# Token convolution, two attention blocks, FP8 feed-forward and expert routing

A Trainium2 kernel in raw Bass, and a series of changes to it. Each change is traced through the code, then its result is given.

The kernel carries `B` = 16 batch indices through two halves: `f` (token convolution, attention, feed-forward) and `g` (distance attention, expert mixing and routing). `FIRST` runs once for index 0, a hardware loop of 15 turns runs `BOTH`, in which the `f` stages work on index `it + 1` and the `g` stages on index `it`, and `SECOND` finishes the last index. Each engine walks the same stage order through `segments` and does its own part of each stage. `Signal` semaphores order producers and consumers of SBUF buffers, with thresholds that grow by `per * by` for each index. Three `Banks` objects hand eight PSUM banks out, each in a fixed rotation: `take` makes the tensor engine wait for the previous reader, and `read` makes a reader wait for the bank's fill count.

## The inputs

The reference program's inputs, by name, type and shape:

~~~text
x: float32 [16, 250, 256]
L0_tok_Wv: float32 [256, 256]
L0_tok_bv: float32 [256]
L0_tok_Wo: float32 [256, 256]
L0_tok_bo: float32 [256]
L0_tok_decay_w: float32 [32]
L0_attn_Wq: float32 [256, 256]
L0_attn_bq: float32 [256]
L0_attn_Wk: float32 [256, 256]
L0_attn_bk: float32 [256]
L0_attn_Wv: float32 [256, 256]
L0_attn_bv: float32 [256]
L0_attn_Wp: float32 [256, 256]
L0_attn_bp: float32 [256]
L0_ffn_w1: float32 [1024, 256]
L0_ffn_b1: float32 [1024]
L0_ffn_w2: float32 [256, 1024]
L0_ffn_b2: float32 [256]
L1_attn_wq: float32 [256, 256]
L1_attn_bq: float32 [256]
L1_attn_wk: float32 [256, 256]
L1_attn_bk: float32 [256]
L1_attn_wv: float32 [256, 256]
L1_attn_bv: float32 [256]
L1_attn_wo: float32 [256, 256]
L1_attn_bo: float32 [256]
L1_ffn_w_gate: float32 [256, 8]
L1_ffn_w_expert: float32 [256, 256]
L1_ffn_b_expert: float32 [256]
~~~

## The kernel

This version passes the check below. Parts that the changes do not touch are left out, as marked.

~~~python
from contextlib import ExitStack
import concourse.bass as bass
from concourse import mybir
ALU = mybir.AluOpType
ACT = mybir.ActivationFunctionType
AX = mybir.AxisListType
F32 = mybir.dt.float32
F16 = mybir.dt.float16
BF16 = mybir.dt.bfloat16
F8 = mybir.dt.float8e4
P = 128
B = 16
TIN = 250
T = TIN + 1
TP = 256
T1 = T - P
D = 256
NH = 16
HD = D // NH
HPH = P // HD
HID = 4 * D
NE = 8
TAPS = 32
CAP = 100.0
EPS = 1e-5
GUARD = 1e-12
ROWM = 3 * HD
MSCALE = 256.0
NSCALE = 16.0
BIG = 60000.0
NEG = -1e30
FIRST = ["tok_s", "tok_h", "f_t", "f_qkv", "f_a0", "f_a1", "f_a2", "f_a3", "f_m",
         "f_b0", "f_b1", "f_b2", "f_b3", "f_b4", "f_n", "f_o", "f_t2", "ff_a0", "ff_a1", "ff_a2",
         "ff_a3", "ff_b"]
SECOND = ["g_t", "g_qkv", "g_sq", "g_a0", "g_a1", "g_a2", "g_a3", "g_m", "g_b0", "g_b1", "g_b2",
          "g_b3", "g_b4", "g_b5", "g_b6", "g_b7", "g_b8", "g_b9", "g_n", "g_o", "g_t2", "moe", "route"]
BOTH = ["g_t", "tok_s", "g_qkv", "tok_h", "g_sq", "f_t", "f_qkv", "g_a0", "f_a0", "g_a1", "f_a1",
        "g_a2", "f_a2", "g_a3", "f_a3", "g_m", "f_m", "g_b0", "f_b0", "g_b1", "f_b1", "g_b2",
        "f_b2", "g_b3", "f_b3", "g_b4", "f_b4", "g_b5", "f_n", "g_b6", "f_o", "g_b7", "f_t2",
        "g_b8", "ff_a0", "g_b9", "ff_a1", "g_n", "ff_a2", "g_o", "ff_a3", "g_t2", "moe",
        "ff_b", "route"]
assert sorted(BOTH) == sorted(FIRST + SECOND)
GENERAL = {"tok_s": 1, "tok_h": 1, "f_t": 1, "f_qkv": 3, "f_m": 1, "f_n": 3, "f_o": 1, "f_t2": 1,
           "ff_a0": 1, "ff_a1": 1, "ff_a2": 1, "ff_a3": 1, "ff_b": 1,
           "g_t": 1, "g_qkv": 3, "g_sq": 1, "g_m": 1, "g_n": 3, "g_o": 1, "g_t2": 1, "moe": 2,
           "route": 1}
SCORES = {**{f"f_a{g}": 3 for g in range(4)}, **{f"f_b{g}": 4 for g in range(4)},
          **{f"g_a{g}": 4 for g in range(4)}, **{f"g_b{g}": 2 for g in range(8)}}
VALUES = {**{f"f_b{g}": 1 for g in range(1, 5)}, **{f"g_b{g}": 1 for g in (3, 5, 7, 9)}}
class Count:
    def __init__(self, const, per=0, turn=None):
        self.const, self.per, self.turn = const, per, turn
    def plus(self, n):
        return Count(self.const + n, self.per, self.turn)
    def wait(self, eng, sem):
        if self.per == 0:
            if self.const > 0:
                eng.wait_ge(sem, self.const)
        else:
            eng.wait_ge(sem, self.turn * self.per + self.const)
class Signal:
    def __init__(self, sem, per, by=1):
        self.sem, self.per, self.by = sem, per, by
    def inc(self, ins):
        return ins.then_inc(self.sem, self.by)
    def wait(self, eng, b, n=None):
        n = self.per if n is None else n
        Count(b.const * self.per * self.by + n * self.by, b.per * self.per * self.by, b.turn).wait(eng, self.sem)
    def wait_before(self, eng, b):
        self.wait(eng, b, 0)
class Banks:
    def __init__(self, tiles, full, uses):
        self.tiles, self.full, self.readers = tiles, full, {}
        self.place, self.users = {}, {}
        for seg, order in (("first", FIRST), ("loop", BOTH), ("last", SECOND)):
            users = self.users[seg] = [[] for _ in tiles]
            turns = [(stage, k) for stage in order for k in range(uses.get(stage, 0))]
            for at, turn in enumerate(turns):
                self.place[seg, turn] = (at % len(tiles), len(users[at % len(tiles)]))
                users[at % len(tiles)].append(turn)
    def take(self, pe, seg, stage, k, it):
        i, n = self.place[seg, (stage, k)]
        if n > 0:
            before = self.users[seg][i][n - 1]
            signal, count = self.readers[before]
            signal.wait(pe, sequence(seg, before[0], it), count)
        elif seg != "first":
            before = self.users["loop"][i][-1]
            signal, _ = self.readers[before]
            last = sequence("loop", before[0], it).plus(-1)
            signal.wait(pe, last if seg == "loop" else Count(last.const + B - 1))
            if seg == "loop":
                self.readers[self.users["first"][i][-1]][0].wait(pe, Count(0, 1, it))
        return self.tiles[i], self.full[i]
    def read(self, eng, seg, stage, k, it):
        i, n = self.place[seg, (stage, k)]
        first, loop = len(self.users["first"][i]), len(self.users["loop"][i])
        turns = {"first": Count(n + 1), "loop": Count(first + n + 1, loop, it),
                 "last": Count(first + (B - 1) * loop + n + 1)}[seg]
        turns.wait(eng, self.full[i])
        return self.tiles[i]
def sequence(seg, stage, it):
    if seg == "first":
        return Count(0)
    if seg == "last":
        return Count(B - 1)
    return Count(0, 1, it) if stage in SECOND else Count(1, 1, it)
def build(nc, x, conv, wts, out):
    with ExitStack() as ctx:
        def sb(name, shape, dt=F32):
            return ctx.enter_context(nc.sbuf_tensor(name, shape, dt))
        def sem(name):
            return ctx.enter_context(nc.semaphore(name))
        def signal(name, per, by=1):
            return Signal(sem(name), per, by)
        banks = [ctx.enter_context(nc.psum_tensor(f"bank{i}", [P, 512], F32)) for i in range(8)]
        gen = Banks(banks[0:3], [sem(f"general_full{i}") for i in range(3)], GENERAL)
        sco = Banks(banks[3:7], [sem(f"scores_full{i}") for i in range(4)], SCORES)
        val = Banks(banks[7:8], [sem("values_full")], VALUES)
        wc = sb("wc", [P, 2, D])
        toep = sb("toep", [P, 2, TP])
        wf = {n: sb(f"wf_{n}", [P, 2, D]) for n in "qkvo"}
        wg = {n: sb(f"wg_{n}", [P, 2, D]) for n in "qkvo"}
        w1 = sb("w1", [P, 2, HID])
        w2 = sb("w2", [P, HID // P, D], F8)
        weg = sb("weg", [P, 2, D + NE])
        row = {n: sb(f"row_{n}", [P, D]) for n in ("bo", "fv", "fo", "b2", "gv", "go", "be")}
        hbias, b2q = sb("hbias", [P, D]), sb("b2q", [P, D], F16)
        col = sb("col", [P, 10])
        colk = sb("colk", [P, 4])
        col1 = sb("col1", [P, HID // P])
        bvb = sb("bvb", [P, 2, P])
        dw, dws = sb("dw", [P, TAPS]), sb("dws", [P, 1])
        zeros = sb("zeros", [P, P])
        ident, identb = sb("ident", [P, P]), sb("identb", [P, P], BF16)
        mask_q, mask_k = sb("mask_q", [P, P], BF16), sb("mask_k", [P, P], BF16)
        tri, ones = sb("tri", [P, P], BF16), sb("ones", [P, P], BF16)
        heads_of = sb("heads_of", [P, 2, NH])
        iota_e, rank_e = sb("iota_e", [P, 2, NE], mybir.dt.int32), sb("rank_e", [P, 2, NE])
        lead = sb("lead", [1, 5, TP], F16)
        epsc = sb("epsc", [P, 1])
        class Half:
            def __init__(self, h):
                self.h = sb(h + "_h", [P, 2, D])
                self.hb = sb(h + "_hb", [P, 2, D])
                self.y = sb(h + "_y", [P, 2, D])
                self.yt = sb(h + "_yt", [P, 2, TP])
                self.y2 = sb(h + "_y2", [P, 2, D])
                self.yt2 = sb(h + "_yt2", [P, 2, TP])
                self.parts = {n: sb(f"{h}_{n}", [P, 2, TP], F16) for n in ("qh", "ql", "kh", "kl")}
                self.Q = sb(h + "_Q", [P, NH, TP], F16)
                self.K = sb(h + "_K", [P, NH, TP], F16)
                self.V = sb(h + "_V", [P, 2, NH, 32])
                self.ext = sb(h + "_ext", [P, 2, NH])
                self.pv = sb(h + "_pv", [P, 4, TP])
                self.o = sb(h + "_o", [P, 2, D])
                self.ot = sb(h + "_ot", [P, 2, TP])
                self.rs = sb(h + "_rs", [P, 2, NH])
                self.st = sb(h + "_st", [P, 2, 6])
                self.mv = sb(h + "_mv", [P, 2, 2])
                self.ln = sb(h + "_ln", [P, 3, 2])
        f, g = Half("f"), Half("g")
        NPR = 8
# ... lines 164 to 185 left out
        near_d = nc.dram_tensor("near_scratch", (NH, TP), F16, kind="Internal").ap()
        loaded = sem("loaded")
        made = sem("made")
        pre_pe, pre_dve, pre_act = sem("pre_pe"), sem("pre_dve"), sem("pre_act")
        rows_set = sem("rows_set")
        x_in = signal("x_in", 2, 16)
        s_sT = signal("sT_ready", 1)
        out_done = signal("out_done", 2, 16)
        class Sig:
            def __init__(self, h, ln):
                self.h = signal(h + "_h_ready", 1)
                self.ln = signal(h + "_ln", 7)
                self.lna = signal(h + "_ln_act", 2)
                self.yt = signal(h + "_yt_ready", 1)
                self.high = signal(h + "_high", 4)
                self.rest = signal(h + "_rest", 4)
                self.v = signal(h + "_v_ready", 1)
                self.hb = signal(h + "_hb_ready", 1)
                self.pv = signal(h + "_pv_ready", 4)
                self.rs = signal(h + "_rs_ready", 2)
                self.o = signal(h + "_o_ready", 2)
                self.ot = signal(h + "_ot_ready", 1)
                self.h2 = signal(h + "_h2_ready", 1)
                self.ln2 = signal(h + "_ln2", 7)
                self.lna2 = signal(h + "_ln2_act", 2)
                self.yt2 = signal(h + "_yt2_ready", 1)
                self.pr = signal(h + "_probs", NH if h == "f" else NH // 2)
# ... lines 213 to 222 left out
        g_ext = signal("g_ext", NH)
        g_guard = signal("g_guarded", 1)
        g_ln = signal("g_near", 2)
        g_n16 = signal("g_near16", 1)
        g_nd = signal("g_near_out", 1, 16)
        g_nb = signal("g_near_in", 1, 16)
        g_cl = signal("g_clamped", NH)
        g_log = signal("g_log", NH // 2)
        g_dist = signal("g_dist", NH // 2)
        g_shift = signal("g_shifted", NH)
        m_z = signal("z_ready", 4)
        m_ex = signal("m_exp", 1)
        m_r = signal("routing", 13)
        m_out = signal("result", 2)
        gen.readers = {
            ("tok_s", 0): (s_sT, 1), ("tok_h", 0): (sf.h, 1), ("f_t", 0): (sf.yt, 1), ("g_t", 0): (sg.yt, 1),
            ("f_m", 0): (f_nm, 1), ("g_m", 0): (g_n16, 1), ("f_o", 0): (sf.h2, 1), ("g_o", 0): (sg.h2, 1),
            ("f_t2", 0): (sf.yt2, 1), ("g_t2", 0): (sg.yt2, 1), ("ff_b", 0): (f_h2b, 1), ("g_sq", 0): (g_nl, 1),
            ("moe", 0): (m_z, 2), ("moe", 1): (m_z, 4), ("route", 0): (m_r, 10),
            **{(f"ff_a{k}", 0): (f_hid, 2 * k + 2) for k in range(4)},
            **{(h + "_qkv", k): (s.rest, 2 * k + 2) for h, s in (("f", sf), ("g", sg)) for k in range(2)},
            ("f_qkv", 2): (sf.v, 1), ("g_qkv", 2): (sg.v, 1),
            **{(h + "_n", k): (s.o, k + 1) for h, s in (("f", sf), ("g", sg)) for k in range(2)},
            ("f_n", 2): (sf.ot, 1), ("g_n", 2): (sg.ot, 1)}
        sco.readers = {
            **{(f"f_a{n}", k): (f_ext, 3 * n + k + 1) for n in range(4) for k in range(3)},
            **{(f"f_b{n}", k): (sf.pr, 4 * n + k + 1) for n in range(4) for k in range(4)},
            **{(f"g_a{n}", k): (g_ext, 4 * n + k + 1) for n in range(4) for k in range(4)},
            **{(f"g_b{n}", k): (g_cl, 2 * n + k + 1) for n in range(8) for k in range(2)}}
        val.readers = {**{(f"f_b{n}", 0): (sf.pv, n) for n in range(1, 5)},
                       **{(f"g_b{n}", 0): (sg.pv, (n - 1) // 2) for n in (3, 5, 7, 9)}}
        MADE = 25
        settles = sem("settles")
        def settled(eng):
            eng.sem_inc(settles, 1)
        NLOAD = 2 + 8 + 2 + 2 + 2 + 7 + 5 + 2
        block = ctx.enter_context(nc.Block())
        def segments(eng):
            for stage in FIRST:
                yield "first", stage, sequence("first", stage, None), None
            with eng.Fori(0, B - 1) as it:
                for stage in BOTH:
                    yield "loop", stage, sequence("loop", stage, it), it
            for stage in SECOND:
                yield "last", stage, sequence("last", stage, None), None
        def index(b):
            return b.const if b.per == 0 else b.turn + b.const
        @block.sync
        def _(sp):
            def halves(w):
                return w.rearrange("(k p) n -> p k n", p=P)
            def load(dst, src):
                sp.dma_start(dst, src).then_inc(loaded, 16)
            load(wvt, halves(wts["tok_Wv"]))
            load(wot, halves(wts["tok_WoT"]))
            for n in "qkvo":
                load(wf[n][:], halves(wts["f_" + n]))
                load(wg[n][:], halves(wts["g_" + n]))
            load(toep[:, 0, :], conv[0:P, :])
            load(toep[0:TIN - P, 1, :], conv[P:TIN, :])
            load(w1[:], halves(wts["w1T"]))
            load(w2raw, wts["w2T"].rearrange("(k p) n -> p k n", p=P))
            load(weg[:, :, 0:D], halves(wts["we"]))
            load(weg[:, :, D:], halves(wts["wgate"]))
            for n in row:
                load(row[n][:], bass.AP(wts["b_" + n].tensor, 0, [[0, P], [1, D]]))
            for i, n in enumerate(("cf_q", "cf_k", "cg_q", "cg_k", "c_tok")):
                load(col[:, 2 * i:2 * i + 2], wts[n])
            load(col1[:], wts["c_b1"])
            load(dw[:], bass.AP(wts["decay"].tensor, 0, [[0, P], [1, TAPS]]))
            sp.wait_ge(made, MADE)
            def lead_row(n):
                return bass.AP(lead[:].tensor, n * TP, [[5 * TP, 1], [0, NH], [1, TP]])
            for dst, at, src in ((f.Q, ROWM, 3), (f.K, ROWM, 1), (f.K, ROWM + 1, 0), (g.Q, ROWM + 2, 2),
                                 (g.Q, ROWM + 3, 2), (g.K, ROWM, 2), (g.K, ROWM + 1, 2)):
                sp.dma_start(dst[at:at + 1, :, :], lead_row(src))\
                  .then_inc(rows_set, 16)
            def stack(half, sig, b, count):
                for n in range(2):
                    hs = slice(n * HPH, (n + 1) * HPH)
                    sig.high.wait(sp, b, 1 + n)
                    settled(sp)
                    for at in (0, HD):
                        count.inc(sp.dma_start(half.Q[at:at + HD, hs, :], half.parts["qh"][:, n, :]))
                    sig.high.wait(sp, b, 3 + n)
                    settled(sp)
                    for at in (0, 2 * HD):
                        count.inc(sp.dma_start(half.K[at:at + HD, hs, :], half.parts["kh"][:, n, :]))
                for n in range(2):
                    hs = slice(n * HPH, (n + 1) * HPH)
                    sig.rest.wait(sp, b, 1 + n)
                    settled(sp)
                    count.inc(sp.dma_start(half.Q[2 * HD:3 * HD, hs, :], half.parts["ql"][:, n, :]))
                    sig.rest.wait(sp, b, 3 + n)
                    settled(sp)
                    count.inc(sp.dma_start(half.K[HD:2 * HD, hs, :], half.parts["kl"][:, n, :]))
            for seg, stage, b, it in segments(sp):
                i = index(b)
                if stage == "tok_s":
                    if seg == "loop":
                        sf.h.wait(sp, b, 0)
                        settled(sp)
                    x_in.inc(sp.dma_start(xs[:, 0, :], x[bass.ds(i, 1), 0:P, :].rearrange("o p d -> (o p) d")))
                    x_in.inc(sp.dma_start(xs[0:TIN - P, 1, :], x[bass.ds(i, 1), P:TIN, :].rearrange("o p d -> (o p) d")))
                if stage == "f_qkv":
                    sf.pv.wait(sp, b, 0)
                    settled(sp)
                    stack(f, sf, b, f_stack)
                    f_stack.inc(sp.dma_start(f.Q[ROWM + 1:ROWM + 2, :, :], lead_row(4)))
                if stage == "f_m":
                    f_nm.wait(sp, b)
                    settled(sp)
                    f_ext.wait(sp, b)
                    settled(sp)
                    f_row.inc(sp.dma_start(f.Q[ROWM + 1:ROWM + 2, :, :], nm[:, :]))
                if stage == "g_qkv":
                    sg.pv.wait(sp, b, 0)
                    settled(sp)
                    stack(g, sg, b, g_stack)
                if stage == "g_sq":
                    g_nh.wait(sp, b)
                    settled(sp)
                    g_nl.wait(sp, b)
                    settled(sp)
                    for n, part in enumerate((nh_, nl_)):
                        g_stack.inc(sp.dma_start(g.Q[ROWM + n:ROWM + n + 1, :, :], part[:, 0, :]))
                        g_stack.inc(sp.dma_start(g.K[ROWM + 2 + n:ROWM + 3 + n, :, :], part[:, 1, :]))
                if stage == "g_m":
                    g_n16.wait(sp, b)
                    settled(sp)
                    g_nb.wait(sp, b, 0)
                    settled(sp)
                    g_nd.inc(sp.dma_start(near_d, near16[:, :]))
                    g_nd.wait(sp, b)
                    settled(sp)
                    g_shift.wait(sp, b, 0)
                    settled(sp)
                    g_nb.inc(sp.dma_start(nearb[:], bass.AP(near_d.tensor, 0, [[0, P], [TP, NH], [1, TP]])))
                if stage == "route":
                    m_out.wait(sp, b, 1)
                    settled(sp)
                    out_done.inc(sp.dma_start(out[bass.ds(i, 1), 0:P, :].rearrange("o p d -> (o p) d"), res[:, 0, :]))
                    m_out.wait(sp, b, 2)
                    settled(sp)
                    out_done.inc(sp.dma_start(out[bass.ds(i, 1), P:T, :].rearrange("o p d -> (o p) d"), res[0:T1, 1, :]))
            out_done.wait(sp, Count(B - 1))
        @block.gpsimd
        def _(po):
            n = 0
            def step(ins):
                nonlocal n
                n += 1
                ins.then_inc(made, 1)
            def settle():
                po.wait_ge(made, n)
            for t in (f.Q, f.K, g.Q, g.K, zeros, ident, identb, mask_q, mask_k, heads_of, lead, epsc):
                step(po.memset(t[:], EPS if t is epsc else 0.0))
            step(po.memset(tri[:], 1.0))
            step(po.memset(ones[:], 1.0))
            settle()
            for t in (ident, identb):
                step(po.affine_select(out=t[:], in_=t[:], compare_op=ALU.not_equal, fill=1.0, base=0,
                                      pattern=[[-1, P]], channel_multiplier=1))
            step(po.affine_select(out=mask_q[:], in_=mask_q[:], compare_op=ALU.is_ge, fill=NEG, base=0,
                                  pattern=[[-1, P]], channel_multiplier=1))
            step(po.affine_select(out=mask_k[:], in_=mask_k[:], compare_op=ALU.is_ge, fill=NEG, base=0,
                                  pattern=[[1, P]], channel_multiplier=-1))
            step(po.affine_select(out=tri[:], in_=tri[:], compare_op=ALU.is_ge, fill=0.0, base=0,
                                  pattern=[[1, P]], channel_multiplier=-1))
            step(po.iota(iota_e[:], pattern=[[0, 2], [-1, NE]], base=NE, channel_multiplier=0))
            step(po.memset(lead[0:1, 0, :], MSCALE))
            step(po.memset(lead[0:1, 2, :], NSCALE))
            step(po.memset(lead[0:1, 3, :], BIG))
            step(po.memset(lead[0:1, 1, :].rearrange("o (s c) -> o s c", c=4)[:, :, 3], -BIG))
            settle()
            step(po.tensor_copy(rank_e[:], iota_e[:]))
            assert n == MADE, n
            po.wait_ge(pre_dve, 1)
            for seg, stage, b, it in segments(po):
                if stage == "f_qkv":
                    sf.h.wait(po, b)
                    sg.h.wait(po, b, 0)
                    sf.hb.inc(po.tensor_tensor(f.hb[:], f.h[:], row["fo"][:, None, :].to_broadcast([P, 2, D]), ALU.add))
                if stage == "g_qkv":
                    sg.h.wait(po, b)
                    m_out.wait(po, b, 0)
                    sg.hb.inc(po.tensor_tensor(g.hb[:], g.h[:], row["go"][:, None, :].to_broadcast([P, 2, D]), ALU.add))
                if stage.startswith("g_b") and 1 <= int(stage[3:]) <= 8:
                    n2 = int(stage[3:]) - 1
                    if n2 == 0:
                        g_nb.wait(po, b)
                    g_dist.wait(po, b, n2 + 1)
                    for h in (2 * n2, 2 * n2 + 1):
                        t = gpr[:, h % NPR, :]
                        g_shift.inc(po.tensor_tensor(
                            t.rearrange("p (k i) -> p k i", k=2), t.rearrange("p (k i) -> p k i", k=2),
                            nearb[:, h:h + 1, :].to_broadcast([P, 2, TP]), ALU.subtract))
        @block.scalar
        def _(ac):
            nc.scalar.preload_act_table_set("natural_log_exp_and_others")
            def norm_scale(half, ln, lna, at, b):
                ln.wait(ac, b, 2)
                lna.inc(ac.activation(half.ln[:, 0, :], half.mv[:, :, 1], ACT.Ln, bias=epsc[:, 0:1]))
                lna.wait(ac, b, 1)
                lna.inc(ac.activation(half.ln[:, 1, :], half.ln[:, 0, :], ACT.Exp, scale=-0.5))
            def high_parts(seg, stage, b, it, half, sig, cq, ck, kscale):
                for k, (name, c) in enumerate((("qh", cq), ("kh", ck))):
                    bank = gen.read(ac, seg, stage, k, it)
                    for n in range(2):
                        sig.high.inc(ac.activation(half.parts[name][:, n, :], bank[:, n * TP:(n + 1) * TP],
                                                   ACT.Identity, bias=c[:, n:n + 1]))
            def evict(seg, stage, k, it, dst, sig):
                bank = gen.read(ac, seg, stage, k, it)
                ins = ac.activation(dst, bank[:, 0:512], ACT.Copy)
                sig.inc(ins)
            for seg, stage, b, it in segments(ac):
# ... lines 439 to 486 left out
                        bank = val.read(ac, seg, stage, 0, it)
                        sf.pv.inc(ac.activation(f.pv[:, n4 - 1, :], bank[:, 0:TP], ACT.Copy))
                if stage.startswith("g_b"):
                    n2 = int(stage[3:])
                    def pair(n):
                        return gpr[:, 2 * n % NPR:2 * n % NPR + 2, :].rearrange("p h t -> p (h t)")
                    if n2 < 8:
                        g_cl.wait(ac, b, 2 * n2 + 2)
                        g_log.inc(ac.activation(pair(n2), pair(n2), ACT.Ln))
                        g_log.wait(ac, b, n2 + 1)
                        g_dist.inc(ac.activation(pair(n2), pair(n2), ACT.Exp, scale=0.5))
                    if 1 <= n2 <= 8:
                        g_shift.wait(ac, b, 2 * n2)
                        sg.pr.inc(ac.activation(pair(n2 - 1), pair(n2 - 1), ACT.Exp, scale=-1.0))
                    if stage in VALUES:
                        n4 = (n2 - 3) // 2
                        bank = val.read(ac, seg, stage, 0, it)
                        sg.pv.inc(ac.activation(g.pv[:, n4, :], bank[:, 0:TP], ACT.Copy))
                if stage in ("f_n", "g_n"):
                    half, sig = (f, sf) if stage == "f_n" else (g, sg)
                    bank = gen.read(ac, seg, stage, 2, it)
                    sig.ot.inc(ac.activation(half.ot[:].rearrange("p k t -> p (k t)"), bank[:, :], ACT.Copy))
                if stage in ("f_o", "g_o"):
                    half, sig = (f, sf) if stage == "f_o" else (g, sg)
                    norm_scale(half, sig.ln2, sig.lna2, 1, b)
                if stage in ("f_t2", "g_t2"):
                    half, sig = (f, sf) if stage == "f_t2" else (g, sg)
                    bank = gen.read(ac, seg, stage, 0, it)
                    sig.yt2.inc(ac.activation(half.yt2[:].rearrange("p k t -> p (k t)"), bank[:, :], ACT.Copy))
                if stage.startswith("ff_a"):
                    k = int(stage[4:])
                    bank = gen.read(ac, seg, stage, 0, it)
                    settled(ac)
                    for n in range(2):
                        ins = ac.activation(h8[:, 2 * k + n, :], bank[:, n * TP:(n + 1) * TP], ACT.Relu,
                                            bias=col1[:, 2 * k + n:2 * k + n + 1], saturate=False)
                        f_hid.inc(ins)
                if stage == "route":
                    m_r.wait(ac, b, 2)
                    m_ex.inc(ac.activation(r["ex"][:], r["dif"][:], ACT.Exp))
        @block.tensor
        def _(pe):
            pe.wait_ge(loaded, 16 * NLOAD)
            pe.wait_ge(made, MADE)
            pe.wait_ge(pre_dve, 1)
            pe.wait_ge(rows_set, 16 * 7)
            for n in range(2):
                for m in range(2):
                    pe.matmul(banks[0][:, n * D:(n + 1) * D], wvt[:, m, n * P:(n + 1) * P], wot[:, m, :],
                              start=(m == 0), stop=(m == 1))
            for m in range(2):
                mm = pe.matmul(banks[1][:, 0:D], bvb[:, m, :], wot[:, m, :], start=(m == 0), stop=(m == 1))
            mm.then_inc(pre_pe, 1)
            pe.wait_ge(pre_dve, 2)
            def project(dst, lhs, rhs, full):
                for n in range(2):
                    for m in range(2):
                        mm = pe.matmul(dst[:, n * TP:(n + 1) * TP], lhs[:, m, n * P:(n + 1) * P], rhs[:, m, :],
                                       start=(m == 0), stop=(m == 1))
                mm.then_inc(full, 1)
            def flip(dst, src, full):
                for n in range(2):
                    for m in range(2):
                        mm = pe.transpose(dst[:, n * TP + m * P:n * TP + (m + 1) * P],
                                          src[:, m, n * P:(n + 1) * P], ident[:, :])
                mm.then_inc(full, 1)
# ... lines 553 to 567 left out
            for seg, stage, b, it in segments(pe):
# ... lines 569 to 676 left out
                        values(seg, stage, it, b, n4, g, gpr, False)
                if stage in ("f_n", "g_n"):
                    sig.pv.wait(pe, b)
                    for n in range(2):
                        bank, full = gen.take(pe, seg, stage, n, it)
                        for k in range(4):
                            mm = pe.transpose(bank[:, k * P:(k + 1) * P], half.pv[:, k, n * P:(n + 1) * P], ident[:, :])
                        mm.then_inc(full, 1)
                    sig.o.wait(pe, b)
                    bank, full = gen.take(pe, seg, stage, 2, it)
                    flip(bank, half.o, full)
                if stage in ("f_o", "g_o"):
                    sig.ot.wait(pe, b)
                    bank, full = gen.take(pe, seg, stage, 0, it)
                    project(bank, half.ot, (wf if half is f else wg)["o"], full)
                if stage in ("f_t2", "g_t2"):
                    sig.ln2.wait(pe, b)
                    bank, full = gen.take(pe, seg, stage, 0, it)
                    flip(bank, half.y2, full)
                if stage.startswith("ff_a"):
                    k = int(stage[4:])
                    if k == 0:
                        sf.yt2.wait(pe, b)
                    bank, full = gen.take(pe, seg, stage, 0, it)
                    for n in range(2):
                        for m in range(2):
                            mm = pe.matmul(bank[:, n * TP:(n + 1) * TP], w1[:, m, (2 * k + n) * P:(2 * k + n + 1) * P],
                                           f.yt2[:, m, :], start=(m == 0), stop=(m == 1))
                    mm.then_inc(full, 1)
                if stage == "ff_b":
                    f_hid.wait(pe, b)
                    bank, full = gen.take(pe, seg, stage, 0, it)
                    settled(pe)
                    for n in range(2):
                        for k in range(HID // P):
                            mm = pe.matmul(bank[:, n * TP:(n + 1) * TP], h8[:, k, n * P:(n + 1) * P], w2[:, k, :],
                                           start=(k == 0), stop=(k == HID // P - 1))
                    mm.then_inc(full, 1)
                if stage == "moe":
                    sg.yt2.wait(pe, b)
                    for n in range(2):
                        bank, full = gen.take(pe, seg, stage, n, it)
                        for m in range(2):
                            mm = pe.matmul(bank[:, 0:D + NE], g.yt2[:, m, n * P:(n + 1) * P], weg[:, m, :],
                                           start=(m == 0), stop=(m == 1))
                        mm.then_inc(full, 1)
                if stage == "route":
                    m_r.wait(pe, b, 8)
                    bank, full = gen.take(pe, seg, stage, 0, it)
                    pe.matmul(bank[:, 0:NE], tri[:, :], oh[:, 0, :], start=True, stop=True)
                    pe.matmul(bank[:, NE:2 * NE], ones[:, :], oh[:, 0, :], start=True, stop=False)
                    pe.matmul(bank[:, NE:2 * NE], tri[:, :], oh[:, 1, :], start=False, stop=True)
                    pe.matmul(bank[:, 2 * NE:3 * NE], ones[:, :], oh[:, 0, :], start=True, stop=False)
                    mm = pe.matmul(bank[:, 2 * NE:3 * NE], ones[0:T1, :], oh[0:T1, 1, :], start=False, stop=True)
                    mm.then_inc(full, 1)
        @block.vector
        def _(ve):
            ve.wait_ge(loaded, 16 * NLOAD)
            ve.wait_ge(made, MADE)
            own = sem("pre_steps")
            n_own = 0
            def step(ins):
                nonlocal n_own
                n_own += 1
                ins.then_inc(own, 1)
            def settle():
                ve.wait_ge(own, n_own)
            def pair(t):
                return t[:].rearrange("p a b -> p (a b)")
            step(ve.tensor_copy(w2[:], w2raw, saturate=False))
            step(ve.tensor_copy(b2q[:], row["b2"][:]))
# ... lines 748 to 767 left out
            def wide(t):
                return t[:, None, :].to_broadcast([P, 2, D])
            def two(bank):
                return bank[:, 0:512].rearrange("p (k d) -> p k d", k=2)
            def norm(half, src, dst, ln, lna, b):
                for k in range(2):
                    ins = ve.bn_stats(half.st[:, k, :], src[:, k, :])
                ln.inc(ins)
                ln.wait(ve, b, 1)
                settled(ve)
                for k in range(2):
                    ins = ve.bn_aggr(half.mv[:, k, :], half.st[:, k, :])
# ... lines 780 to 794 left out
            for seg, stage, b, it in segments(ve):
# ... lines 796 to 867 left out
                if stage in ("f_o", "g_o"):
                    bank = gen.read(ve, seg, stage, 0, it)
                    sig.hb.wait(ve, b)
                    ins = ve.tensor_tensor(half.hb[:], two(bank), half.hb[:], ALU.add)
                    sig.h2.inc(ins)
                    sig.h2.wait(ve, b)
                    norm(half, half.hb, half.y2, sig.ln2, sig.lna2, b)
                if stage == "ff_b":
# ... lines 876 to 885 left out
                if stage == "route":
                    def wide2(t):
                        return t[:, :, None].to_broadcast([P, 2, NE])
                    k = 0
                    def link(ins):
                        nonlocal k
                        k += 1
                        m_r.inc(ins)
                        m_r.wait(ve, b, k)
# ... lines 895 to 915 left out
def _rows(a, n):
    return a.reshape(1, n)
def kernel(**inputs):
    import numpy as np
# ... lines 920 to 923 left out
    def cols(v):
        return np.ascontiguousarray(v.reshape(-1, P).T)
    w = {
        "tok_Wv": a["L0_tok_Wv"], "tok_WoT": a["L0_tok_Wo"].T,
# ... lines 928 to 945 left out
    for name, v in [("x", a["x"]), ("conv", conv)] + list(w.items()):
        v = np.ascontiguousarray(v)
        arrays["in_" + name] = v
        args[name] = nc.dram_tensor("in_" + name, v.shape, mybir.dt.from_np(v.dtype), kind="ExternalInput").ap()
    out = nc.dram_tensor("out_0", (B, T, D), F32, kind="ExternalOutput").ap()
    build(nc, args["x"], args["conv"], {n: args[n] for n in w}, out)
    r = run(nc, [arrays], core_ids=[0])
    return r.results[0]["out_0"]
~~~

## The check

Each version is built for the chip and then run in the instruction-level simulator with its race detector on. The run must end, and the outputs must be finite and agree with the reference within bounds. A version can fail by a data race (a PSUM bank conflict among them), a semaphore race, a deadlock, NaN or inf, wrong values, a read of memory that it has not written, or a refusal by the build. The simulator fills memory that was never written with NaN and refuses most reads of bytes that still belong to an earlier tile.

## Change 1, to the kernel above

~~~diff
--- before.py
+++ after.py
@@ -301,7 +301,6 @@
                 for n in range(2):
                     hs = slice(n * HPH, (n + 1) * HPH)
                     sig.high.wait(sp, b, 1 + n)
-                    settled(sp)
                     for at in (0, HD):
                         count.inc(sp.dma_start(half.Q[at:at + HD, hs, :], half.parts["qh"][:, n, :]))
                     sig.high.wait(sp, b, 3 + n)
@@ -311,10 +310,8 @@
                 for n in range(2):
                     hs = slice(n * HPH, (n + 1) * HPH)
                     sig.rest.wait(sp, b, 1 + n)
-                    settled(sp)
                     count.inc(sp.dma_start(half.Q[2 * HD:3 * HD, hs, :], half.parts["ql"][:, n, :]))
                     sig.rest.wait(sp, b, 3 + n)
-                    settled(sp)
                     count.inc(sp.dma_start(half.K[HD:2 * HD, hs, :], half.parts["kl"][:, n, :]))
             for seg, stage, b, it in segments(sp):
                 i = index(b)
@@ -349,14 +346,10 @@
                         g_stack.inc(sp.dma_start(g.K[ROWM + 2 + n:ROWM + 3 + n, :, :], part[:, 1, :]))
                 if stage == "g_m":
                     g_n16.wait(sp, b)
-                    settled(sp)
                     g_nb.wait(sp, b, 0)
-                    settled(sp)
                     g_nd.inc(sp.dma_start(near_d, near16[:, :]))
                     g_nd.wait(sp, b)
-                    settled(sp)
                     g_shift.wait(sp, b, 0)
-                    settled(sp)
                     g_nb.inc(sp.dma_start(nearb[:], bass.AP(near_d.tensor, 0, [[0, P], [TP, NH], [1, TP]])))
                 if stage == "route":
                     m_out.wait(sp, b, 1)
@@ -401,7 +394,7 @@
             for seg, stage, b, it in segments(po):
                 if stage == "f_qkv":
                     sf.h.wait(po, b)
-                    sg.h.wait(po, b, 0)
+                    sf.h2.wait(po, b, 0)
                     sf.hb.inc(po.tensor_tensor(f.hb[:], f.h[:], row["fo"][:, None, :].to_broadcast([P, 2, D]), ALU.add))
                 if stage == "g_qkv":
                     sg.h.wait(po, b)
~~~

The change removes seven of the `settled(sp)` calls in `stack` and the `g_m` stage, and makes the gpsimd write of `f.hb` wait on `sf.h2` instead of `sg.h`. Two things are to be checked: whether every vector read of the previous index's `f.hb` has ended before gpsimd rewrites it, and whether each DMA in `stack` and `g_m` is ordered behind its producers by the remaining waits.

In loop turn `it`, `f_qkv` runs with `Count(1, 1, it)`, so the removed `sg.h.wait(po, b, 0)` asked for `sg.h` at `it + 1`. `BOTH` lists `g_qkv` before `f_qkv`, and there gpsimd runs `sg.h.wait(po, b)` with `Count(0, 1, it)` and `per` 1, which is also `it + 1`. The write of `f.hb` therefore stays behind every read that the old wait covered. The new `sf.h2.wait(po, b, 0)` needs `it + 1` adds from `f_o`, all of the first segment or earlier turns, so it closes no circle.

The body of `settled` is `eng.sem_inc(settles, 1)`, which holds nothing. `high_parts` increments `sig.high` after `qh` 0, `qh` 1, `kh` 0 and `kh` 1, and `stack` still waits for `1 + n` and `3 + n`; the `sig.rest` waits also stand above their DMAs.

In `g_m`, the store follows `g_n16` and 16·`it` counts of `g_nb`. The load of `nearb` follows `g_nd` at 16·(`it` + 1) and `g_shift` at 16·`it`, the subtractions that read the old `nearb`. Every producer and earlier reader is still waited for.

Verdict: it passes the check.

Result: the version passed the check.

## Change 2, on top of change 1

~~~diff
--- before.py
+++ after.py
@@ -252,9 +252,8 @@
         val.readers = {**{(f"f_b{n}", 0): (sf.pv, n) for n in range(1, 5)},
                        **{(f"g_b{n}", 0): (sg.pv, (n - 1) // 2) for n in (3, 5, 7, 9)}}
         MADE = 25
-        settles = sem("settles")
         def settled(eng):
-            eng.sem_inc(settles, 1)
+            eng.wait_ge(made, MADE)
         NLOAD = 2 + 8 + 2 + 2 + 2 + 7 + 5 + 2
         block = ctx.enter_context(nc.Block())
         def segments(eng):
@@ -304,7 +303,6 @@
                     for at in (0, HD):
                         count.inc(sp.dma_start(half.Q[at:at + HD, hs, :], half.parts["qh"][:, n, :]))
                     sig.high.wait(sp, b, 3 + n)
-                    settled(sp)
                     for at in (0, 2 * HD):
                         count.inc(sp.dma_start(half.K[at:at + HD, hs, :], half.parts["kh"][:, n, :]))
                 for n in range(2):
@@ -323,24 +321,18 @@
                     x_in.inc(sp.dma_start(xs[0:TIN - P, 1, :], x[bass.ds(i, 1), P:TIN, :].rearrange("o p d -> (o p) d")))
                 if stage == "f_qkv":
                     sf.pv.wait(sp, b, 0)
-                    settled(sp)
                     stack(f, sf, b, f_stack)
                     f_stack.inc(sp.dma_start(f.Q[ROWM + 1:ROWM + 2, :, :], lead_row(4)))
                 if stage == "f_m":
                     f_nm.wait(sp, b)
-                    settled(sp)
                     f_ext.wait(sp, b)
-                    settled(sp)
                     f_row.inc(sp.dma_start(f.Q[ROWM + 1:ROWM + 2, :, :], nm[:, :]))
                 if stage == "g_qkv":
                     sg.pv.wait(sp, b, 0)
-                    settled(sp)
                     stack(g, sg, b, g_stack)
                 if stage == "g_sq":
                     g_nh.wait(sp, b)
-                    settled(sp)
                     g_nl.wait(sp, b)
-                    settled(sp)
                     for n, part in enumerate((nh_, nl_)):
                         g_stack.inc(sp.dma_start(g.Q[ROWM + n:ROWM + n + 1, :, :], part[:, 0, :]))
                         g_stack.inc(sp.dma_start(g.K[ROWM + 2 + n:ROWM + 3 + n, :, :], part[:, 1, :]))
~~~

The change turns `settled` from an increment of `settles` into a wait for `made` to reach `MADE`, drops the `settles` semaphore, and removes seven `settled(sp)` calls. Two things are to be checked: whether `made` stays at `MADE` for every engine that still calls `settled`, and whether the DMAs into `f.Q`, `f.K`, `g.Q` and `g.K` are ordered by the signal waits alone.

Gpsimd's `step` attaches one increment of `made` to each of 14 memsets, 5 `affine_select` calls, one `iota`, 4 writes of `lead` and one copy, which is 25, as its assert demands. Its `settle` calls wait only for `made` at 14 and 24, counts it has already issued, so 25 is reached without another engine. `wait_ge` takes nothing away. The sync, tensor and vector engines pass this threshold before their stages, and scalar's call in `ff_a` cannot be left waiting.

The seven removed calls were increments in the version it starts from, so no wait is lost. In loop `f_qkv`, `sf.pv.wait(sp, b, 0)` asks for 4·(`it` + 1). The fourth copy of `f.pv` belongs to `f_b4`, whose matmuls follow the scores of `f_b3`, so the old `f.Q` and `f.K` have been read. For `g` the fourth copy is in `g_b9`, after scores end in `g_b7`.

The parts then follow `sig.high` and `sig.rest`, `nm` follows `f_nm` and `f_ext`, and `nh_` and `nl_` follow `g_nh` and `g_nl`.

Verdict: it passes the check.

Result: the version passed the check.

## Change 3, on top of change 2

~~~diff
--- before.py
+++ after.py
@@ -252,8 +252,9 @@
         val.readers = {**{(f"f_b{n}", 0): (sf.pv, n) for n in range(1, 5)},
                        **{(f"g_b{n}", 0): (sg.pv, (n - 1) // 2) for n in (3, 5, 7, 9)}}
         MADE = 25
+        settles = sem("settles")
         def settled(eng):
-            eng.wait_ge(made, MADE)
+            eng.sem_inc(settles, 1)
         NLOAD = 2 + 8 + 2 + 2 + 2 + 7 + 5 + 2
         block = ctx.enter_context(nc.Block())
         def segments(eng):
@@ -300,9 +301,11 @@
                 for n in range(2):
                     hs = slice(n * HPH, (n + 1) * HPH)
                     sig.high.wait(sp, b, 1 + n)
+                    settled(sp)
                     for at in (0, HD):
                         count.inc(sp.dma_start(half.Q[at:at + HD, hs, :], half.parts["qh"][:, n, :]))
                     sig.high.wait(sp, b, 3 + n)
+                    settled(sp)
                     for at in (0, 2 * HD):
                         count.inc(sp.dma_start(half.K[at:at + HD, hs, :], half.parts["kh"][:, n, :]))
                 for n in range(2):
@@ -316,7 +319,6 @@
                 if stage == "tok_s":
                     if seg == "loop":
                         sf.h.wait(sp, b, 0)
-                        settled(sp)
                     x_in.inc(sp.dma_start(xs[:, 0, :], x[bass.ds(i, 1), 0:P, :].rearrange("o p d -> (o p) d")))
                     x_in.inc(sp.dma_start(xs[0:TIN - P, 1, :], x[bass.ds(i, 1), P:TIN, :].rearrange("o p d -> (o p) d")))
                 if stage == "f_qkv":
@@ -386,7 +388,7 @@
             for seg, stage, b, it in segments(po):
                 if stage == "f_qkv":
                     sf.h.wait(po, b)
-                    sf.h2.wait(po, b, 0)
+                    sg.h.wait(po, b, 0)
                     sf.hb.inc(po.tensor_tensor(f.hb[:], f.h[:], row["fo"][:, None, :].to_broadcast([P, 2, D]), ALU.add))
                 if stage == "g_qkv":
                     sg.h.wait(po, b)
~~~

The change makes `settled` increment `settles` again, adds two calls in `stack`, removes the one in `tok_s`, and returns the gpsimd wait before `f.hb` to `sg.h`. Two things are to be checked: whether the wait on `sf.h` alone keeps the `xs` loads behind the last reads of `xs`, and whether `sg.h` covers the last read of `f.hb` before its rewrite.

In loop `tok_s`, `sf.h.wait(sp, b, 0)` with `Count(1, 1, it)` asks for `it + 1`. `gen.readers` lists `("tok_h", 0): (sf.h, 1)`, so that count means the `tok_h` bank of index `it` has been read. The tensor engine fills that bank after the `tok_s` matmuls of that index, and matmuls complete in program order. In the version it starts from, the removed call was `eng.wait_ge(made, MADE)`, a threshold the sync engine passes once before `segments(sp)`. The `xs` loads lose no order, and the two calls added to `stack` are increments that hold nothing.

At `f_qkv`, `sg.h.wait(po, b, 0)` asks for `it + 1`, the count that gpsimd already passes in `g_qkv` of the same turn. What leaves is `sf.h2` at `it + 1`. The remaining `sf.h.wait(po, b)` implies it: `sf.h` for index `it + 1` follows a `tok_h` fill, which the tensor engine issues after `sig.ln2.wait(pe, b)` in `f_t2` of index `it`. Those `ln2` counts come from `norm`, called after `sig.h2.wait(ve, b)`. The rewrite of `f.hb` keeps all its predecessors.

Verdict: it passes the check.

Result: the version passed the check.
